# A change to a kernel

A Trainium2 kernel in raw Bass. Each change is traced through the code before it is run; then its result is given, and at the end why.

## The inputs

The reference program's inputs, by name, type and shape:

~~~text
L0_attn_hidden: float32 [4, 512, 256]
L0_attn_time_decay: float32 [256]
L0_attn_time_first: float32 [256]
L0_attn_time_mix_key: float32 [1, 1, 256]
L0_attn_time_mix_value: float32 [1, 1, 256]
L0_attn_time_mix_receptance: float32 [1, 1, 256]
L0_attn_Wk: float32 [256, 256]
L0_attn_Wv: float32 [256, 256]
L0_attn_Wr: float32 [256, 256]
L0_attn_Wo: float32 [256, 256]
L0_ffn_w_router: float32 [16, 256]
L0_ffn_w_gate: float32 [16, 256, 256]
L0_ffn_w_up: float32 [16, 256, 256]
L0_ffn_w_down: float32 [16, 256, 256]
~~~

## The kernel

This version passes the check below. Parts that the changes do not touch are left out, as marked.

~~~python
import concourse.bass as bass
from concourse import mybir
from contextlib import ExitStack
BATCH, SEQ, D = 4, 512, 256
E, TOPK = 16, 4
P = 128
C = D // P
TOK = BATCH * SEQ
T = TOK // P
TB = SEQ // P
ROWS = TOK * TOPK
UNIT = 2 * P
LEVELS = ROWS // (E * P)
# ... lines 14 to 21 stand in the diff
IDLE = LEVELS
IDLE_ROW = E * PLACE + LEVELS * P
ODD = 2 * E * PLACE
GROUPS = T // 2
# ... lines 26 to 32 stand in the diff
    ALU = mybir.AluOpType
# ... lines 34 to 45 stand in the diff
            return ctx.enter_context(nc.sbuf_tensor(name, shape, dt))
        def sem(name):
            return ctx.enter_context(nc.semaphore(name))
        wdn = sb("wdn", [P, C, E, D])
        wgu = sb("wgu", [P, E, C, 2 * D])
        kv = sb("kv", [P, 2, C, TOK])
        kT, vT = kv[:, 0], kv[:, 1]
        y4 = kv[:, :, :, :].rearrange("p a c n -> p (a c) n")
        rT = sb("rT", [P, C, TOK])
        woT = sb("woT", [P, C, D])
        ident = sb("ident", [P, P])
        vec = sb("vec", [P, 5 * C])
# ... lines 58 to 66 stand in the diff
        XG = 4
# ... lines 68 to 74 stand in the diff
            return arena[:, at[0] - n:at[0]]
        xnT = carve(XNT).rearrange("p (c b s) -> p c b s", c=C, b=BATCH)
# ... lines 77 to 86 stand in the diff
        num = carve(SEQ + 1)
        den = carve(SEQ + 1)
        args = carve(3 * SEQ).rearrange("p (a s) -> p a s", a=3)
# ... lines 90 to 105 stand in the diff
                n *= s
            v = scr_of[0][:, scr_at[0]:scr_at[0] + n]
            scr_at[0] += n
            assert scr_at[0] <= scr_end[0]
            if len(shape) == 1:
                return v
            names = "abc"[:len(shape)]
            return v.rearrange(f"p ({' '.join(names)}) -> p {' '.join(names)}", **dict(zip(names, shape)))
# ... lines 114 to 119 left out
        base = [scratch(E) for _ in range(BATCH + 1)]
# ... lines 121 to 126 left out
        before, ones = (scratch(P // 2).bitcast(f16) for _ in range(2))
        by_expert = scratch(2, E)
        spill_end, spill = (by_expert[:, n, :] for n in range(2))
# ... lines 130 to 136 stand in the diff
        sel = sel_flat.rearrange("p (t e) -> p t e", t=T)
        rsum, rinv, wsum, winv = (scratch(T) for _ in range(4))
# ... lines 139 to 145 left out
        ps = ctx.enter_context(nc.psum_tensor("ps", [P, 8, 512], f32))
        B_XT, B_G, B_HT, B_Y, B_R = 0, 1, 5, 6, 7
        XT_BANK = [B_XT, B_HT]
        LAST_Y_BANK = [(B_Y, B_XT), (B_HT, B_G)]
        XN_BANK = [(B_XT, B_Y), (B_HT, B_G + 3)]
        logits = ps[:, B_R, 0:T * E].rearrange("p (t e) -> p t e", t=T)
# ... lines 152 to 165 stand in the diff
        xn_ready = [sem(f"xn_ready{b}") for b in range(BATCH)]
        xnt_psum, xnt_ready = sem("xnt_psum"), sem("xnt_ready")
        zcol = sem("zcol")
        mix_ready = sem("mix_ready")
        decay_ready = sem("decay_ready")
        proj_psum, proj_out = sem("proj_psum"), sem("proj_out")
        logits_ready, z_ready, ez_ready = sem("logits_ready"), sem("z_ready"), sem("ez_ready")
        sel_ready, count_ready = sem("sel_ready"), sem("count_ready")
        place_ready, due_known = sem("place_ready"), sem("due_known")
        x_out = [sem(f"x_out{i}") for i in range(4)]
        tiles_out = sem("tiles_out")
        slots_known, weights_ready = sem("slots_known"), sem("weights_ready")
# ... lines 178 to 184 stand in the diff
        last_y_psum, last_y_ready = sem("last_y_psum"), sem("last_y_ready")
        args_ready, exps_ready = sem("args_ready"), sem("exps_ready")
# ... lines 187 to 193 stand in the diff
            sem("acc_ready"), sem("silu_ready"), sem("s_psum"), sem("s_ready"), sem("res_ready"))
        ffn_times_s = sem("ffn_times_s")
        AGAIN = range(GROUPS, 2 * GROUPS - 1)
        def finished(m):
            return m + (1 if m < GROUPS - 1 else 2)
        def uses(m):
            return 1 + m // RINGS
# ... lines 201 to 205 left out
        def tiles(i):
            if i < E // 2:
                return [(2 * i % (E // 2) + j, 2 * i // (E // 2)) for j in range(2)]
            if i < E:
                return [(i, j) for j in range(2)]
            return [(2 * i % E + j, 2 * i // E) for j in range(2)]
        def experts(i):
            return tuple(e for e, _ in tiles(i))
# ... lines 214 to 227 stand in the diff
            def level(k):
                if k < BLOCKS:
                    with eng.If(blocks > FIRST // 2 + k):
                        body(FIRST + 2 * k)
                        body(FIRST + 2 * k + 1)
                        level(k + 1)
            level(0)
# ... lines 235 to 241 left out
        order = [(n, part) for p in range(PIECES)
                 for n, parts in ((p, USES), (p + 1, ARGS), (p, ENDS)) if n < PIECES for part in parts]
        spent, whole = 0.0, sum(US[part] for _, part in order)
# ... lines 245 to 267 left out
        def _(sp):
            for b in range(BATCH):
                sp.dma_start(x_sb[:, b * TB:(b + 1) * TB, :], x_v[:, b]).then_inc(x_in_s[b], 16)
            sp.dma_start(woT[:, :, :], woT_in.rearrange("(c p) n -> p c n", p=P)).then_inc(wo_in, 16)
            sp.dma_start(wdn[:, :, :, :].rearrange("p c e n -> p (c e n)"), wd_in).then_inc(wdn_in, 16)
            for k in range(2):
                ee = slice(k * LEVELS, (k + 1) * LEVELS)
# ... lines 275 to 310 stand in the diff
                sp.dma_start(out_v[:, tiles_of(m)], acc[:, q].rearrange("p (t n) -> p t n", t=2)).then_inc(out_stored[q], 16)
            sp.wait_ge(due_known, 1)
            for level in range(2):
                tiles_due = sp.value_load(due[0:1, level:level + 1], min_val=1, max_val=T)
                sp.wait_ge(tiles_out, tiles_due)
                if level == 0:
# ... lines 317 to 320 left out
                    sp.wait_ge(mix_ready, BATCH * 3)
                    load(2)
                    load(3)
# ... lines 324 to 369 stand in the diff
            for m in range(RINGS, GROUPS):
                sp.wait_ge(out_stored[m % RINGS], 16 * ring_uses(m))
# ... lines 372 to 377 stand in the diff
        @block.gpsimd
        def _(pool):
            done = [0]
            def link(ins):
                done[0] += 1
                ins.then_inc(pool_step, 1)
                pool.wait_ge(pool_step, done[0])
            link(pool.memset(ident[:, :], 0.0))
            pool.affine_select(out=ident[:, :], in_=ident[:, :], compare_op=ALU.not_equal, fill=1.0,
                               base=0, pattern=[[-1, P]], channel_multiplier=1).then_inc(consts, 1)
            pool.memset(mhalf, -0.5).then_inc(consts, 1)
            link(pool.memset(keep, 1.0))
            pool.memset(keep[:, :, 0:1], 0.0).then_inc(consts, 1)
            pool.memset(ones, 1.0).then_inc(consts, 1)
            pool.memset(ones16, 1.0).then_inc(consts, 1)
            link(pool.memset(before, 1.0))
            pool.affine_select(out=before, in_=before, compare_op=ALU.is_gt, fill=0.0,
                               base=0, pattern=[[1, P]], channel_multiplier=-1).then_inc(consts, 1)
# ... lines 396 to 402 stand in the diff
            for b in range(BATCH):
                t = slice(b * TB, (b + 1) * TB)
# ... lines 405 to 408 left out
            def tile_stored(t):
                pool.wait_ge(x_out[t % 4], 16 * TOPK * (t // 4 + 1))
                pool.sem_inc(tiles_out, 1)
# ... lines 412 to 463 stand in the diff
                act.dma_start(dst, src).then_inc(route_in, 16)
            for w, src in enumerate((wkT_in, wvT_in, wrT_in)):
                act.dma_start(wT[w], src.rearrange("(c p) n -> p c n", p=P)).then_inc(proj_in, 16)
            def load_experts(i):
                act.wait_ge(more_known, 1)
                act.wait_ge(up_psum, i - E // 2 + 1 if i < NEED + 4 else i - 3)
                for a in range(2):
                    n = 2 * (i - NEED) + a
                    expert = act.value_load(more_expert[0:1, n:n + 1], min_val=0, max_val=E - 1)
                    act.dma_start(wgu[:, more_spaces(i)[a]].rearrange("p c n -> p (c n)"),
                                  wgu_in[bass.ds(expert, 1)].rearrange("a p n -> p (a n)")).then_inc(more_loaded[i % 4], 16)
# ... lines 475 to 510 left out
            for b in range(BATCH):
                for w in range(3):
                    for c in range(C):
# ... lines 514 to 519 left out
                        else:
                            nc.scalar.copy(dst, src).then_inc(proj_out, 1)
# ... lines 522 to 526 left out
            def evac_x(i):
                act.wait_ge(xt_psum, i + 1)
                wait(act, up_psum, i - 1)
                nc.scalar.copy(xTg[:, i % 2].rearrange("p c t -> p (c t)"), ps[:, XT_BANK[i % 2], :]).then_inc(xt_ready, 1)
            def silu(i, par):
# ... lines 532 to 541 stand in the diff
            def silu_acc(m):
                act.wait_ge(acc_ready, finished(m))
                nc.scalar.activation(acc[:, m % RINGS, :], acc[:, m % RINGS, :], ACT.Silu).then_inc(silu_ready, 1)
            def begin(i):
# ... lines 546 to 557 left out
                if i == 2:
# ... lines 559 to 571 stand in the diff
                end(units - 1)
# ... lines 573 to 579 stand in the diff
            def optional_from(units):
                if units == NP:
                    drain(units)
                    return
                if units == FIRST:
                    with act.If(blocks > units // 2):
                        two_more(units)
                    with act.Else():
                        drain(units)
                else:
                    with act.If(blocks <= units // 2):
                        drain(units)
                    with act.Else():
                        two_more(units)
            def two_more(units):
                end(units - 1)
                begin(units)
                end(units)
                begin(units + 1)
                optional_from(units + 2)
            for i in range(FIRST):
# ... lines 601 to 607 stand in the diff
                    end(i)
            optional_from(FIRST)
# ... lines 610 to 615 left out
            for j in range(2):
                act.wait_ge(acc_ready, GROUPS + j)
# ... lines 618 to 623 left out
        def _(pe):
# ... lines 625 to 686 left out
            def between1(n):
                if n == 1:
# ... lines 689 to 695 stand in the diff
            project(2)
            count_ended()
            project(3)
            def transpose_x(i):
                pe.wait_ge(xg_in[i % XG], 32 * (i // XG + 1))
                wait(pe, xt_ready, i - 1)
# ... lines 702 to 706 left out
            def gate_up(i, par, spaces):
                pe.wait_ge(xt_ready, i + 1)
                pieces = [(spaces[0], 0, UNIT)] if spaces[0] == spaces[1] else [(e, a * P, P) for a, e in enumerate(spaces)]
                for half, free, done in ((0, sg_ready, gate_psum), (1, h_ready, up_psum)):
                    wait(pe, free, i - 1)
                    for e, first, n in pieces:
                        for h in range(C):
                            at_n = half * D + h * P
# ... lines 715 to 772 left out
            def drain(units):
                end(units - 1)
                gate_up_more(units - 1)
                for n in range(2):
                    down_last(n, units - 2 + n, n, down_weights(units - 2 + n))
                for n in range(LATE_S, GROUPS):
                    project_out(n, LATE_S_BANK[n - LATE_S])
            def optional_from(units):
                if units == NP:
                    drain(units)
                    return
                if units == FIRST:
                    with pe.If(blocks > units // 2):
                        two_more(units)
                    with pe.Else():
                        drain(units)
                else:
                    with pe.If(blocks <= units // 2):
                        drain(units)
                    with pe.Else():
                        two_more(units)
            def two_more(units):
                end(units - 1)
                begin(units)
                end(units)
                begin(units + 1)
                optional_from(units + 2)
            for i in range(FIRST):
                if i == 1:
                    pe.wait_ge(proj_out, BATCH * 3 * C)
# ... lines 803 to 809 stand in the diff
            optional_from(FIRST)
        @block.vector
        def _(dve):
            V = nc.vector
            done = [0]
            def link(ins):
                done[0] += 1
                ins.then_inc(dve_step, 1)
                dve.wait_ge(dve_step, done[0])
            def inner(a, n=E):
                return a.unsqueeze(2).to_broadcast([a.shape[0], a.shape[1], n])
# ... lines 821 to 868 left out
            flat = lambda a: a.rearrange("p a b -> p (a b)")
# ... lines 870 to 872 left out
            def choose(b):
                tt = slice(b * TB, (b + 1) * TB)
# ... lines 875 to 888 left out
                V.tensor_tensor(sel[:, tt], gt[:, tt], eq[:, tt], ALU.add).then_inc(sel_ready, 1)
            dve.wait_ge(consts, N_CONSTS)
            dve.wait_ge(decay_ready, 1)
            V.tensor_scalar(decay[:, :], decay[:, :], -1.0, None, ALU.mult)
            over = lambda a, n=TB: a.unsqueeze(1).to_broadcast([P, n, E])
            def places_of(b):
                tt = slice(b * TB, (b + 1) * TB)
# ... lines 896 to 905 stand in the diff
                for level in range(2):
                    ins = V.tensor_tensor(below[0:1, level], pos[0:1].rearrange("p t e -> p e t"),
# ... lines 908 to 927 left out
            dve.wait_ge(sel_ready, BATCH)
            V.tensor_tensor(z, lg, inner(m8[:, :, 0]), ALU.subtract).then_inc(z_ready, 1)
# ... lines 930 to 934 left out
            by_slot = lambda a: a.unsqueeze(2).to_broadcast([P, T, TOPK, E])
            def row_weights():
# ... lines 937 to 944 stand in the diff
                link(V.tensor_tensor(wsel, prob, sel, ALU.mult))
                link(V.tensor_reduce(wsum, wsel, X, ALU.add))
                link(V.reciprocal(winv, wsum))
                link(V.tensor_tensor(coef, wsel, inner(winv), ALU.mult))
# ... lines 949 to 954 stand in the diff
                link(V.tensor_scalar(ntr, ntilei, ODD - P, None, ALU.bitwise_and))
                link(V.tensor_scalar(spill, ntr, float(-LEVELS * P), 0.0, ALU.add, ALU.max))
# ... lines 957 to 960 left out
                V.tensor_scalar(ended[:, 1], ended[:, 0], of_expert[:, 1:2], None, ALU.mult).then_inc(ended_ready, 1)
            def due_in_time():
# ... lines 963 to 965 left out
                link(V.tensor_reduce(late_f, most, X, ALU.max))
# ... lines 967 to 985 stand in the diff
                link(V.tensor_scalar(c, c, 1, None, ALU.logical_shift_right))
# ... lines 987 to 992 stand in the diff
            mixed(2, 2)
# ... lines 994 to 998 left out
            def hidden(i, par):
                dve.wait_ge(sg_ready, i + 1)
                dve.wait_ge(up_psum, i + 1)
# ... lines 1002 to 1007 stand in the diff
                k, v, r = kT[:, c, cols], vT[:, c, cols], rT[:, c, cols]
                w, first = decay[:, c:c + 1], vec[:, C + c:C + c + 1]
# ... lines 1010 to 1040 left out
                elif part == "end":
                    link(V.tensor_tensor(ta, ta, tb, ALU.mult))
# ... lines 1043 to 1051 stand in the diff
                        t = 2 * g + j
                        a, y = acc[:, q, j * D:(j + 1) * D], y4[:, k, (2 * q + j) * D:(2 * q + j + 1) * D]
# ... lines 1054 to 1059 left out
                ins.then_inc(acc_ready, 1)
            def gated(m):
                q, g = m % RINGS, m % GROUPS
                dve.wait_ge(silu_ready, finished(m))
# ... lines 1064 to 1066 left out
                dve.wait_ge(xre_in[q], 16 * uses(m))
                V.tensor_tensor(acc[:, q], acc[:, q], xre[:, q], ALU.add).then_inc(res_ready, 1)
            more_tiles()
# ... lines 1070 to 1076 stand in the diff
                for m in GATED_AT.get(i, ()):
                    gated(m)
# ... lines 1079 to 1089 stand in the diff
            gated(5)
            gated(6)
            last = GROUPS - 1
            q = last % RINGS
            dve.wait_ge(out_stored[q], 16 * ring_uses(last - RINGS))
            def last_tile(j, slots=range(TOPK)):
# ... lines 1096 to 1102 stand in the diff
                    else:
                        ins = V.scalar_tensor_tensor(out=a, in0=y, scalar=coef4[:, t, k:k + 1], in1=a, op0=ALU.mult, op1=ALU.add)
                    if k < TOPK - 1:
                        link(ins)
                    else:
                        ins.then_inc(acc_ready, 1)
            def last_gated(j):
                dve.wait_ge(silu_ready, last + j + 1)
                dve.wait_ge(s_ready, GROUPS)
                a = acc[:, q, j * D:(j + 1) * D]
                link(V.tensor_tensor(a, a, rT[:, j, 2 * last * P:2 * (last + 1) * P], ALU.mult))
# ... lines 1114 to 1122 stand in the diff
                    summed(m)
                    gated(m)
# ... lines 1125 to 1147 left out
~~~

## The check

Each version is built for the chip and then run in the instruction-level simulator with its race detector on. The run must end, and the outputs must be finite and agree with the reference within bounds. A version can fail by a data race, a semaphore race, a deadlock, NaN or inf, wrong values, a read of memory that it has not written, or a refusal by the build. The simulator fills memory that was never written with NaN and refuses most reads of bytes that still belong to an earlier tile.

## Change 1, to the kernel above

~~~diff
--- before.py
+++ after.py
@@ -14,8 +14,10 @@
 NEED = LEVELS * E // 2
 MORE = 3 * 16
 FIRST = NEED + 2
-LAG = 6
-LEAVING = 2 * (NEED + LAG - FIRST)
+ROW = D + E
+SLOTS = 6
+WIDE = 3 * SLOTS
+JUNK = 1 + ROWS
 NP = NEED + MORE // 2
 BLOCKS = (NP - FIRST) // 2
 PLACE = TOK + P
@@ -26,7 +28,7 @@
 LN_EPS = 1e-5
 NEG_INF = -1e38
 AHEAD_MAX = 34.5
-assert LEVELS == 4 and NEED == 32 and C == 2 and NP % 2 == 0
+assert LEVELS == 4 and NEED == 32 and C == 2 and NP % 2 == 0 and WIDE < FIRST - 2
 def rwkv_times_moe(nc, x_in, vec_in, wkT_in, wvT_in, wrT_in, woT_in, wrouT_in, wgu_in, wd_in, out):
     f32, i32 = mybir.dt.float32, mybir.dt.int32
     f16 = mybir.dt.float16
@@ -34,12 +36,12 @@
     ACT = mybir.ActivationFunctionType
     X = mybir.AxisListType.X
     places = IDLE_ROW + IDLE * P
-    x_rows = nc.dram_tensor("x_rows", [places, D], f32, kind="Internal").ap()
-    y_rows = nc.dram_tensor("y_rows", [places, D], f32, kind="Internal").ap()
+    x_rows = nc.dram_tensor("x_rows", [places, ROW], f32, kind="Internal").ap()
+    y_tok = nc.dram_tensor("y_tok", [JUNK + P, D], f32, kind="Internal").ap()
     x_v = x_in.rearrange("b (t p) d -> p b t d", p=P)
     out_order = lambda a: a.rearrange("b (t p) d -> p (b t) d", p=P)
     out_v = out_order(out)
-    y_bits = y_rows.bitcast(i32)
+    y_groups = y_tok.bitcast(i32)[1:JUNK].rearrange("(p t s) d -> p t s d", t=T, s=TOPK)
     ctx = ExitStack()
     with ctx:
         def sb(name, shape, dt=f32):
@@ -58,9 +60,13 @@
         decay = sb("decay", [P, C])
         place = sb("place", [P, T, TOPK], i32)
         row_end = sb("row_end", [1, E], i32)
-        zeros = sb("zeros", [P, D])
+        zeros = sb("zeros", [P, ROW])
         more_expert = sb("more_expert", [1, MORE], i32)
-        more_row = sb("more_row", [1, LEAVING + MORE], i32)
+        more_row = sb("more_row", [1, MORE], i32)
+        more_of = sb("more_of", [P, MORE])
+        beyond = sb("beyond", [P, LEVELS, E])
+        junk = sb("junk", [P, 1])
+        by_e = sb("by_e", [P, E])
         due = sb("due", [1, 2], i32)
         used = sb("used", [1, 12], i32)
         coef4 = sb("coef4", [P, T, TOPK])
@@ -68,7 +74,7 @@
         XNT = C * BATCH * (SEQ + 1)
         MIXN = C * SEQ
         RINGS = 4
-        arena = sb("arena", [P, XNT + 6 * MIXN + 3 * C * D + 2 * D])
+        arena = sb("arena", [P, XNT + 6 * MIXN + 3 * C * D + 2 * D + 607])
         at = [0]
         def carve(n):
             at[0] += n
@@ -77,10 +83,16 @@
         mix = [[carve(MIXN).rearrange("p (c s) -> p c s", c=C) for _ in range(3)] for _ in range(2)]
         wT = [carve(C * D).rearrange("p (c n) -> p c n", c=C) for _ in range(3)]
         at[0] = 0
-        xg_own = carve(2 * 2 * D).rearrange("p (b j n) -> p b j n", b=2, j=2)
+        unit_rows = lambda: carve(2 * ROW).rearrange("p (j n) -> p j n", j=2)
+        xg_first = unit_rows()
         xTg = carve(2 * C * UNIT).rearrange("p (b c t) -> p b c t", b=2, c=C)
+        send_at = carve(2 * NP).bitcast(i32).rearrange("p (u j) -> p u j", j=2)
+        picked = carve(2 * E).rearrange("p (j e) -> p j e", j=2)
+        sent, unsent = carve(2), carve(2)
+        at[0] = XNT // 2
+        xg = [xg_first] + [unit_rows() for _ in range(XG - 1)]
+        assert at[0] <= XNT
         sg = carve(2 * C * UNIT).rearrange("p (b n) -> p b n", b=2)
-        xg_mid = carve(2 * 2 * D).rearrange("p (b j n) -> p b j n", b=2, j=2)
         hT = carve(2 * C * UNIT).rearrange("p (b h t) -> p b h t", b=2, h=C)
         ysb = carve(2 * 2 * D).rearrange("p (b j n) -> p b j n", b=2, j=2)
         mrun = carve(SEQ + 1)
@@ -90,16 +102,19 @@
         ta = carve(SEQ)
         tb = carve(SEQ)
         xre = carve(RINGS * 2 * D).rearrange("p (q n) -> p q n", q=RINGS)
-        xg = [xg_own[:, 0], xg_own[:, 1], xg_mid[:, 0], xg_mid[:, 1]]
-        assert len(xg) == XG
         wrou = sb("wrou", [P, C, E])
-        x_sb = wgu[:, E - LEVELS:E].rearrange("p e c n -> p (e c n)").rearrange("p (t n) -> p t n", n=D)
+        not_first = wgu[:, E // 2:].rearrange("p e c n -> p (e c n)")
+        x_at = E // 2 * C * 2 * D - T * ROW
+        x_row = not_first[:, x_at:].rearrange("p (t n) -> p t n", n=ROW)
+        x_sb, to_rows = x_row[:, :, 0:D], x_row[:, :, D:ROW].bitcast(i32)
         LATE = RINGS * 2 * D
         late = sb("late", [P, LATE])
         acc = late[:, :].rearrange("p (q n) -> p q n", q=RINGS)
         lgT = vT[0:E, 1, :].rearrange("e (b s) -> e b s", b=BATCH)
-        scr_of = [wgu[:, E - 2 * LEVELS:E - LEVELS].rearrange("p e c n -> p (e c n)")]
-        scr_at, scr_end = [0], [T * D]
+        y_at = [ysb[:, 0], ysb[:, 1]] + [acc[:, q].rearrange("p (j n) -> p j n", j=2) for q in range(RINGS)]
+        assert len(y_at) == SLOTS
+        scr_of = [not_first]
+        scr_at, scr_end = [0], [x_at]
         def scratch(*shape):
             n = 1
             for s in shape:
@@ -130,7 +145,7 @@
         on_diag, of_expert = scratch(2, E)[0:E], scratch(2)[0:E]
         ended = scratch(2 * MORE // 2).bitcast(f16)[0:E, :].rearrange("e (q n) -> e q n", q=2)
         iota_more, row_base, skipped = (scratch(MORE) for _ in range(3))
-        leaving_rows = scratch(LEAVING)
+        row_at, rows_upto = scratch(T), scratch(LEVELS, E)
         scr_of[0], scr_at[0], scr_end[0] = late, 0, LATE
         prob, slot, keep, z = (scratch(T, E) for _ in range(4))
         sel_flat = scratch(T * E // 2).bitcast(f16)
@@ -152,14 +167,14 @@
         LG_BANK = [B_G, B_G + 1, B_XT, B_Y]
         COUNT_BANK = [B_HT, B_XT, B_Y, B_HT]
         prefix = [ps[:, COUNT_BANK[b], 0:(TB + 1) * E].rearrange("p (t e) -> p t e", t=TB + 1) for b in range(BATCH)]
-        more_ps = ps[0:1, B_R, 0:2 * MORE].rearrange("p (q n) -> p q n", q=2)
+        more_ps = ps[:, B_R, 0:2 * MORE].rearrange("p (q n) -> p q n", q=2)
         x_in_s = [sem(f"x_in{b}") for b in range(BATCH)]
         route_in, proj_in, wo_in = sem("route_in"), sem("proj_in"), sem("wo_in")
         wgu_in_s, wdn_in = [sem(f"wgu_in{i}") for i in range(2 + E // 2)], sem("wdn_in")
         more_loaded = [sem(f"more_loaded{i}") for i in range(4)]
         zeros_ready, zeros_stored, ends_known = sem("zeros_ready"), sem("zeros_stored"), sem("ends_known")
         consts = sem("consts")
-        N_CONSTS = 13
+        N_CONSTS = 16
         var_ready, rstd_ready, nbias_ready = sem("var_ready"), sem("rstd_ready"), sem("nbias_ready")
         lg_psum, lg_ready, lg_copied = sem("lg_psum"), sem("lg_ready"), sem("lg_copied")
         unmix_ready, shift_ready = sem("unmix_ready"), sem("shift_ready")
@@ -178,7 +193,8 @@
         ended_ready, more_psum, more_known = sem("ended_ready"), sem("more_psum"), sem("more_known")
         pool_turn = sem("pool_turn")
         xg_in = [sem(f"xg_in{i}") for i in range(XG)]
-        y_out = [sem(f"y_out{i}") for i in range(2)]
+        send_known = sem("send_known")
+        y_out = [sem(f"y_out{i}") for i in range(SLOTS)]
         xt_psum, xt_ready = sem("xt_psum"), sem("xt_ready")
         gate_psum, up_psum, sg_ready, h_ready = sem("gate_psum"), sem("up_psum"), sem("sg_ready"), sem("h_ready")
         y_psum, y_ready = sem("y_psum"), sem("y_ready")
@@ -187,7 +203,7 @@
         wkv_ready = sem("wkv_ready")
         dve_step, pool_step = sem("dve_step"), sem("pool_step")
         y_in = [sem(f"y_in{i}") for i in range(RINGS)]
-        y_last_in = [sem(f"y_last_in{i}") for i in range(2 * TOPK)]
+        y_last_in = [sem(f"y_last_in{i}") for i in range(4)]
         xre_in = [sem(f"xre_in{i}") for i in range(RINGS)]
         out_stored = [sem(f"out_stored{i}") for i in range(RINGS)]
         acc_ready, silu_ready, s_psum, s_ready, res_ready = (
@@ -214,14 +230,17 @@
         def rows(i, j):
             e, level = tiles(i)[j]
             return e * PLACE + level * P
+        def slot_of(i):
+            return i % SLOTS if i < WIDE else i % 2
+        def sent_before(i, slot):
+            return 32 * sum(slot_of(n) == slot for n in range(i))
         def more_spaces(i):
             return 2 * (i % 4), 2 * (i % 4) + 1
         def wait(eng, s, value):
             if not isinstance(value, int) or value > 0:
                 eng.wait_ge(s, value)
         def units_used(eng):
-            return (eng.value_load(used[0:1, 0:1], min_val=FIRST // 2, max_val=NP // 2),
-                    eng.value_load(used[0:1, 1:2], min_val=FIRST - LAG, max_val=NP - LAG))
+            return eng.value_load(used[0:1, 0:1], min_val=FIRST // 2, max_val=NP // 2)
         def again(eng):
             return eng.value_load(used[0:1, 5:6], min_val=0, max_val=1)
         def optional(eng, blocks, body):
@@ -275,36 +294,43 @@
                 sp.dma_start(wgu[:, ee].rearrange("p e c n -> p e (c n)"),
                              wgu_in[ee].rearrange("e p n -> p e n")).then_inc(wgu_in_s[k], 16)
             sp.wait_ge(zeros_ready, 1)
-            sp.dma_start(x_rows[IDLE_ROW:].rearrange("(p t) d -> p t d", p=P), zeros[:, :].unsqueeze(1).to_broadcast([P, IDLE, D])
+            sp.dma_start(x_rows[IDLE_ROW:].rearrange("(p t) d -> p t d", p=P), zeros[:, :].unsqueeze(1).to_broadcast([P, IDLE, ROW])
                          ).then_inc(zeros_stored, 16)
             sp.wait_ge(ends_known, 1)
             for e in range(E):
                 end = sp.value_load(row_end[0:1, e:e + 1], min_val=0, max_val=E * PLACE - P)
                 sp.dma_start(x_rows[bass.ds(end, P), :], zeros[:, :]).then_inc(zeros_stored, 16)
+            def rows_free(i):
+                wait(sp, xt_psum, i - XG + 1)
+                wait(sp, send_known, i - XG + 1)
             def load(i):
-                wait(sp, xt_psum, i - XG + 1)
+                rows_free(i)
                 for j in range(2):
                     sp.dma_start(xg[i % XG][:, j, :], x_rows[rows(i, j):rows(i, j) + P, :]).then_inc(xg_in[i % XG], 16)
-            def store_y(i):
-                sp.wait_ge(y_ready, i + 1)
+            def load_more(i):
+                rows_free(i)
                 for j in range(2):
-                    sp.dma_start(y_rows[rows(i, j):rows(i, j) + P, :], ysb[:, i % 2, j, :]).then_inc(y_out[i % 2], 16)
-            def tile_row(n):
-                return sp.value_load(more_row[0:1, n], min_val=LEVELS * P, max_val=places - P)
-            def load_more(i):
-                wait(sp, xt_psum, i - XG + 1)
-                for j in range(2):
-                    n = LEAVING + 2 * (i - NEED) + j
-                    row = tile_row(slice(n, n + 1))
+                    n = 2 * (i - NEED) + j
+                    row = sp.value_load(more_row[0:1, n:n + 1], min_val=LEVELS * P, max_val=places - P)
                     sp.dma_start(xg[i % XG][:, j, :], x_rows[bass.ds(row, P), :]).then_inc(xg_in[i % XG], 16)
-            def store_more(ready, value, par, j, row):
-                sp.wait_ge(ready, value)
-                sp.dma_start(y_rows[bass.ds(row, P), :], ysb[:, par, j, :]).then_inc(y_out[par], 16)
             def load_x(m):
                 q = m % RINGS
                 if m >= RINGS:
                     sp.wait_ge(res_ready, finished(m - RINGS))
                 sp.dma_start(xre[:, q].rearrange("p (t n) -> p t n", t=2), out_order(x_in)[:, tiles_of(m)]).then_inc(xre_in[q], 16)
+            def rows_ready(units):
+                for n in range(SLOTS):
+                    sp.wait_ge(y_out[n], sent_before(units, n))
+            def y_ring(q):
+                return y4[:, :, 2 * q * D:2 * (q + 1) * D].bitcast(i32).rearrange("p s (t d) -> p t s d", t=2)
+            def load_y(m):
+                q = m % RINGS
+                if m < RINGS:
+                    sp.wait_ge(wkv_ready, C * (q + 1))
+                else:
+                    sp.wait_ge(acc_ready, finished(m - RINGS))
+                for j in range(2):
+                    sp.dma_start(y_ring(q)[:, j], y_groups[:, 2 * (m % GROUPS) + j]).then_inc(y_in[q], 16)
             def store(m):
                 q = m % RINGS
                 sp.wait_ge(res_ready, finished(m))
@@ -324,46 +350,42 @@
                     sp.wait_ge(slots_known, 1)
                     sp.wait_ge(more_known, 1)
                     once_more = again(sp)
-                    first = sp.value_load(used[0:1, 6:7], min_val=0, max_val=2 * (NP - FIRST))
+                    all_sent = sp.value_load(used[0:1, 3:4], min_val=32 * (FIRST - WIDE) // 2, max_val=32 * NP // 2)
+            Y_AT = {24: 0, 25: 1, 26: 2, 29: 3, 30: 4}
             for i in range(XG, NEED):
                 if i == E:
                     sp.wait_ge(tiles_out, T)
                 load(i)
-                if i >= LAG:
-                    store_y(i - LAG)
                 if i == E // 2:
                     sp.wait_ge(proj_out, BATCH * 3 * C)
                     for m in range(RINGS):
                         load_x(m)
+                if i in Y_AT:
+                    rows_ready(E if Y_AT[i] < 3 else E * 3 // 2)
+                    load_y(Y_AT[i])
             load_more(NEED)
-            store_y(NEED - LAG)
             store(0)
             load_x(RINGS)
             load_more(NEED + 1)
-            store_y(NEED - LAG + 1)
-            def step(i):
-                load_more(i)
-                for j in range(2):
-                    n = 2 * (i - FIRST) + j
-                    store_more(y_ready, i - LAG + 1, i % 2, j, tile_row(slice(n, n + 1)))
-            blocks, low = units_used(sp)
-            optional(sp, blocks, step)
-            last_rows = [tile_row(bass.ds(first + n, 1)) for n in range(2 * LAG - 4, 2 * LAG)]
-            for n in range(LAG):
-                par = (FIRST - LAG + n) % 2
-                for j in range(2):
-                    row = tile_row(bass.ds(first + (2 * n + j), 1)) if n < LAG - 2 else last_rows[2 * (n - LAG + 2) + j]
-                    if n < LAG - 2:
-                        store_more(y_ready, low + n + 1, par, j, row)
-                    else:
-                        store_more(last_y_ready, 2 * (n - LAG + 2) + j + 1, par, j, row)
-                if 0 < n <= 3:
-                    store(n)
-                    load_x(n + RINGS)
+            blocks = units_used(sp)
+            optional(sp, blocks, load_more)
+            for m in range(1, 4):
+                store(m)
+                load_x(m + RINGS)
+            rows_ready(NEED)
+            load_y(5)
+            load_y(6)
+            last = GROUPS - 1
+            q = last % RINGS
+            sp.wait_ge(acc_ready, finished(last - RINGS))
+            for par in range(2):
+                sp.wait_ge(y_out[par], all_sent)
+            for j in range(2):
+                for n in range(2):
+                    k = slice(2 * n, 2 * n + 2)
+                    sp.dma_start(y_ring(q)[:, j, k], y_groups[:, 2 * last + j, k]).then_inc(y_last_in[2 * j + n], 16)
             for m in range(4, 7):
                 store(m)
-            last = GROUPS - 1
-            q = last % RINGS
             for j in range(2):
                 sp.wait_ge(res_ready, last + j + 1)
                 sp.dma_start(out_v[:, 2 * last + j, :], acc[:, q, j * D:(j + 1) * D]).then_inc(out_stored[q], 16)
@@ -372,6 +394,7 @@
             with sp.If(once_more > 0):
                 for m in AGAIN:
                     load_x(m)
+                    load_y(m)
                     store(m)
                 for m in AGAIN[-RINGS:]:
                     sp.wait_ge(out_stored[m % RINGS], 16 * ring_uses(m))
@@ -396,7 +419,8 @@
             for dst, pattern, first, chan in ((iota_more, [[P, MORE]], 0, 0), (row_base, [[P, MORE]], LEVELS * P, 1),
                                               (srow, [[1, TOPK]], 1, 0), (most_due, [[P, 3]], 2 * P, 0),
                                               (base[0], [[PLACE, E]], 1, 0), (limits, [[P, 2], [PLACE, E]], P + 1, 0),
-                                              (leaving_rows, [[PLACE, LEAVING]], (E - LEAVING) * PLACE + (LEVELS - 1) * P, 0)):
+                                              (row_at, [[TOPK, T]], 0, T * TOPK), (rows_upto, [[P, LEVELS], [PLACE, E]], 1, 1),
+                                              (junk[:, :], [[0, 1]], JUNK, 1), (by_e[:, :], [[1, E]], 0, 0)):
                 pool.iota(dst, pattern, base=first, channel_multiplier=chan,
                           allow_small_or_imprecise_dtypes=True).then_inc(consts, 1)
             pool.wait_ge(consts, N_CONSTS)
@@ -412,52 +436,53 @@
             for t in range(T):
                 pool.wait_ge(place_ready, t // TB + 1)
                 for s in range(TOPK):
-                    pool.indirect_dma_start(out=x_rows, in_=x_sb[:, t, :], in_offset=None,
+                    pool.indirect_dma_start(out=x_rows, in_=x_row[:, t, :], in_offset=None,
                                             out_offset=bass.IndirectOffsetOnAxis(ap=place[:, t, s:s + 1], axis=0),
                                             bounds_check=last_row, oob_is_err=False).then_inc(x_out[t % 4], 16)
                     if s == TOPK // 2 - 1 and t > 1:
                         tile_stored(t - 2)
             tile_stored(T - 2)
             tile_stored(T - 1)
-            def rows_ready(units):
-                for par in range(2):
-                    pool.wait_ge(y_out[par], units)
-            def load_slot(q, j, t, k, done):
-                at_n = (2 * q + j) * D
-                pool.indirect_dma_start(out=y4[:, k, at_n:at_n + D].bitcast(i32), out_offset=None, in_=y_bits,
-                                        in_offset=bass.IndirectOffsetOnAxis(ap=place[:, t, TOPK - 1 - k:TOPK - k], axis=0)
-                                        ).then_inc(done, 16)
-            def load_rows(m):
-                q = m % RINGS
-                if m < RINGS:
-                    pool.wait_ge(wkv_ready, C * (q + 1))
+            last_y_row = pool.to_reg(JUNK + P - 1)
+            def send_tile(i, j):
+                pool.indirect_dma_start(out=y_tok, in_=y_at[slot_of(i)][:, j, :], in_offset=None,
+                                        out_offset=bass.IndirectOffsetOnAxis(ap=send_at[:, i, j:j + 1], axis=0),
+                                        bounds_check=last_y_row, oob_is_err=False).then_inc(y_out[slot_of(i)], 16)
+            def send(i):
+                pool.wait_ge(send_known, i + 1)
+                pool.wait_ge(y_ready, i + 1)
+                for j in range(2):
+                    send_tile(i, j)
+            def drain(units):
+                pool.wait_ge(send_known, units)
+                for n in range(2):
+                    for j in range(2):
+                        pool.wait_ge(last_y_ready, 2 * n + j + 1)
+                        send_tile(units - 2 + n, j)
+            def optional_from(units):
+                if units == NP:
+                    drain(units)
+                    return
+                if units == FIRST:
+                    with pool.If(blocks > units // 2):
+                        two_more(units)
+                    with pool.Else():
+                        drain(units)
                 else:
-                    pool.wait_ge(acc_ready, finished(m - RINGS))
-                for j in range(2):
-                    for k in range(TOPK):
-                        load_slot(q, j, 2 * (m % GROUPS) + j, k, y_in[q])
-            rows_ready(32 * (E // 2))
-            for m in range(3):
-                load_rows(m)
-            rows_ready(32 * (E * 3 // 4))
-            load_rows(3)
-            load_rows(4)
-            pool.wait_ge(slots_known, 1)
-            scattered = pool.value_load(used[0:1, 3:4], min_val=32 * (FIRST // 2), max_val=32 * (NP // 2))
-            once_more = again(pool)
-            rows_ready(32 * (NEED // 2))
-            load_rows(5)
-            load_rows(6)
-            last = GROUPS - 1
-            pool.wait_ge(acc_ready, finished(last - RINGS))
-            for par in range(2):
-                pool.wait_ge(y_out[par], scattered)
-            for j in range(2):
-                for k in range(TOPK):
-                    load_slot(last % RINGS, j, 2 * last + j, k, y_last_in[TOPK * j + k])
-            with pool.If(once_more > 0):
-                for m in AGAIN:
-                    load_rows(m)
+                    with pool.If(blocks <= units // 2):
+                        drain(units)
+                    with pool.Else():
+                        two_more(units)
+            def two_more(units):
+                send(units - 2)
+                send(units - 1)
+                optional_from(units + 2)
+            for i in range(FIRST - 2):
+                send(i)
+                if i == E:
+                    pool.wait_ge(slots_known, 1)
+                    blocks = units_used(pool)
+            optional_from(FIRST)
         @block.scalar
         def _(act):
             for dst, src in ((vec[:, :], vec_in), (wrou[:, :, :], wrouT_in.rearrange("(c p) n -> p c n", p=P))):
@@ -532,10 +557,12 @@
                 act.wait_ge(gate_psum, i + 1)
                 wait(act, h_ready, i - 1)
                 nc.scalar.activation(sg[:, par], ps[:, B_G + 2 * par, :], ACT.Silu).then_inc(sg_ready, 1)
-            def evac_y(i, par, scattered):
+            def evac_y(i):
                 act.wait_ge(y_psum, i + 1)
-                wait(act, y_out[par], scattered)
-                nc.scalar.copy(ysb[:, par].rearrange("p j n -> p (j n)"), ps[:, B_Y, :]).then_inc(y_ready, 1)
+                if i == 2:
+                    act.wait_ge(weights_ready, 1)
+                wait(act, y_out[slot_of(i)], sent_before(i, slot_of(i)))
+                nc.scalar.copy(y_at[slot_of(i)].rearrange("p j n -> p (j n)"), ps[:, B_Y, :]).then_inc(y_ready, 1)
             def evac_s(n, bank=B_R):
                 act.wait_ge(s_psum, n + 1)
                 nc.scalar.copy(rT[:, :, 2 * n * P:2 * (n + 1) * P], ps[:, bank, :].rearrange("p (c s) -> p c s", c=C)).then_inc(s_ready, 1)
@@ -559,13 +586,15 @@
                     act.wait_ge(more_known, 1)
                 if i == E // 2:
                     act.wait_ge(tiles_out, T)
+                if i == 1 + LEVELS:
+                    act.wait_ge(tiles_out, 1)
                 if 2 <= i < 2 + LEVELS:
                     load_expert(E // 2 + i - 2)
                 elif E // 2 <= i < E // 2 + LEVELS:
                     load_expert(i + LEVELS)
             def end(i):
                 if i > 1:
-                    evac_y(i - 2, i % 2, 32 * ((i - 2) // 2))
+                    evac_y(i - 2)
                 if i in S_AT:
                     evac_s(S_AT[i])
             def drain(units):
@@ -573,7 +602,7 @@
                 silu(units - 1, (units - 1) % 2)
                 for n in range(2):
                     par = n % 2
-                    act.wait_ge(y_out[par], 32 * (units // 2 - 1))
+                    act.wait_ge(y_out[par], sent_before(units - 2, par))
                     for j in range(2):
                         act.wait_ge(last_y_psum, 2 * n + j + 1)
                         nc.scalar.copy(ysb[:, par, j, :], ps[:, LAST_Y_BANK[n][j], j * D:(j + 1) * D]).then_inc(last_y_ready, 1)
@@ -601,7 +630,7 @@
                 begin(i)
                 if i == NEED - 2:
                     act.wait_ge(slots_known, 1)
-                    blocks, _ = units_used(act)
+                    blocks = units_used(act)
                     once_more = again(act)
                     loads = [act.value_load(used[0:1, n:n + 1], min_val=32, max_val=32 * (NP - NEED) // 4) for n in (11, 7)]
                 if i < FIRST - 1:
@@ -689,7 +718,7 @@
                     count_rows(3)
             def count_ended():
                 pe.wait_ge(ended_ready, 1)
-                nc.tensor.matmul(more_ps, ones[0:E, 0:1], ended, start=True, stop=True).then_inc(more_psum, 1)
+                nc.tensor.matmul(more_ps, ones[0:E, :], ended, start=True, stop=True).then_inc(more_psum, 1)
             count_rows(0)
             project(0, between0)
             project(1, between1)
@@ -803,7 +832,7 @@
                 if i == NEED - 2:
                     pe.wait_ge(more_known, 1)
                     pe.wait_ge(slots_known, 1)
-                    blocks, _ = units_used(pe)
+                    blocks = units_used(pe)
                 begin(i)
                 if i < FIRST - 1:
                     end(i)
@@ -896,10 +925,12 @@
                 dve.wait_ge(count_ready, b + 1)
                 V.tensor_tensor(pos[:, tt], prefix[b][:, 0:TB, :], over(base[b]), ALU.add)
                 link(V.tensor_tensor(base[b + 1], prefix[b][:, TB, :], base[b], ALU.add))
+                V.tensor_tensor_scan(flat(slot[:, tt]), flat(keep[:, tt]), flat(sel[:, tt]), 0.0, ALU.mult, ALU.add)
                 link(V.tensor_tensor(chosen_pos[:, tt], pos[:, tt], sel[:, tt], ALU.mult))
                 for t in range(b * TB, (b + 1) * TB):
                     ins = V.max(k8[:, t, :], chosen_pos[:, t, :])
                 link(ins)
+                V.tensor_tensor(to_rows[:, tt], slot[:, tt], inner(row_at[:, tt]), ALU.add)
                 V.tensor_scalar(place[:, tt, :], k8[:, tt, 0:TOPK], -1.0, None, ALU.add).then_inc(place_ready, 1)
             def levels_due():
                 V.tensor_scalar(row_end[:, :], base[BATCH][0:1], -1.0, None, ALU.add).then_inc(ends_known, 1)
@@ -937,8 +968,7 @@
                 dve.wait_ge(ez_ready, 1)
                 dve.wait_ge(proj_psum, (BATCH - 1) * 3 * C)
                 V.tensor_reduce(rsum, prob, X, ALU.add)
-                link(V.tensor_tensor_scan(flat(slot), flat(keep), flat(sel), 0.0, ALU.mult, ALU.add))
-                V.tensor_tensor(slot, slot, sel, ALU.mult)
+                link(V.tensor_tensor(slot, slot, sel, ALU.mult))
                 link(V.reciprocal(rinv, rsum))
                 V.tensor_tensor(eq4, by_slot(slot), srow.unsqueeze(1).unsqueeze(3).to_broadcast([P, T, TOPK, E]), ALU.is_equal)
                 link(V.tensor_tensor(prob, prob, inner(rinv), ALU.mult))
@@ -949,6 +979,9 @@
                 late4 = late_prod.rearrange("p t (s e) -> p t s e", s=TOPK)
                 link(V.tensor_tensor(late4, eq4, by_slot(coef), ALU.mult))
                 V.tensor_reduce(coef4[:, :, :], late4, X, ALU.add).then_inc(weights_ready, 1)
+            def rows_beyond():
+                link(V.tensor_tensor(beyond[:, :, :], rows_upto, over(base[BATCH], LEVELS), ALU.is_ge))
+                V.tensor_scalar(beyond[:, :, :], beyond[:, :, :], junk[:, 0:1], None, ALU.mult)
             def ended_before():
                 link(V.tensor_tensor(totals, base[BATCH], base[0], ALU.subtract))
                 link(V.tensor_scalar(ntilei, totals, float(P - 1), None, ALU.add))
@@ -967,19 +1000,18 @@
                 V.tensor_copy(used[:, 5:6], late_f)
             def more_tiles():
                 dve.wait_ge(more_psum, 1)
-                V.tensor_scalar(more_expert[:, :], more_ps[:, 0, :], float(E - 1), None, ALU.min)
-                V.tensor_copy(more_row[:, 0:LEAVING], leaving_rows[0:1])
-                link(V.tensor_tensor(skipped[0:1], row_base[0:1], more_ps[:, 1, :], ALU.subtract))
-                V.scalar_tensor_tensor(out=more_row[:, LEAVING:], in0=more_ps[:, 0, :], scalar=float(PLACE), in1=skipped[0:1],
+                V.tensor_copy(more_of[:, :], more_ps[:, 0, :])
+                V.tensor_scalar(more_expert[:, :], more_ps[0:1, 0, :], float(E - 1), None, ALU.min)
+                link(V.tensor_tensor(skipped[0:1], row_base[0:1], more_ps[0:1, 1, :], ALU.subtract))
+                V.scalar_tensor_tensor(out=more_row[:, :], in0=more_ps[0:1, 0, :], scalar=float(PLACE), in1=skipped[0:1],
                                        op0=ALU.mult, op1=ALU.add).then_inc(more_known, 1)
             def slots_done():
                 half, a, b, c = used[:, 0:1], used[:, 9:10], used[:, 10:11], endi
                 link(V.tensor_scalar(endf, spill_end[0:1, E - 1:E], 1.0 / P, float(2 * NEED + 3), ALU.mult, ALU.add))
                 link(V.tensor_scalar(endi, endf, float(2 * FIRST), None, ALU.max))
                 link(V.tensor_scalar(half, endi, 2, None, ALU.logical_shift_right))
-                V.tensor_scalar(used[:, 1:2], half, 2, -LAG, ALU.mult, ALU.add)
-                V.tensor_scalar(used[:, 3:4], half, 32, None, ALU.mult)
-                V.tensor_scalar(used[:, 6:7], half, 4, -2 * FIRST, ALU.mult, ALU.add)
+                V.tensor_scalar(used[:, 1:2], half, 2, -4, ALU.mult, ALU.add)
+                V.tensor_scalar(used[:, 3:4], half, 32, 32 * (WIDE // SLOTS - WIDE // 2), ALU.mult, ALU.add)
                 link(V.tensor_scalar(a, half, -(NEED // 2 - 1), None, ALU.add))
                 link(V.tensor_scalar(b, a, 1, None, ALU.logical_shift_right))
                 link(V.tensor_scalar(c, half, -(NEED // 2 - 2), None, ALU.add))
@@ -987,6 +1019,7 @@
                 V.tensor_scalar(used[:, 11:12], c, (NP - NEED) // 4, 32, ALU.min, ALU.mult)
                 V.tensor_scalar(used[:, 7:8], b, 32, None, ALU.mult).then_inc(slots_known, 1)
             mixed(2, 0)
+            rows_beyond()
             ended_before()
             mixed(2, 1)
             due_in_time()
@@ -1002,6 +1035,25 @@
                 wait(dve, y_psum, i - 1)
                 V.tensor_tensor(hT[:, par].rearrange("p h t -> p (h t)"), sg[:, par], ps[:, B_G + 2 * par + 1, :],
                                 ALU.mult).then_inc(h_ready, 1)
+            def send_rows(i):
+                dve.wait_ge(xg_in[i % XG], 32 * (i // XG + 1))
+                marks = xg[i % XG].bitcast(i32)
+                if i < NEED:
+                    (e, level), (e1, level1) = tiles(i)
+                    flat_marks = marks.rearrange("p j n -> p (j n)")
+                    last = beyond[:, level, e:e + 2] if level == level1 else beyond[:, 0:2, e]
+                    V.tensor_tensor(send_at[:, i, :], flat_marks[:, D + e:ROW + D + e1 + 1:ROW + e1 - e], last,
+                                    ALU.max).then_inc(send_known, 1)
+                    return
+                for j in range(2):
+                    n = 2 * (i - NEED) + j
+                    ins = V.scalar_tensor_tensor(out=picked[:, j], in0=by_e[:, :], scalar=more_of[:, n:n + 1], in1=marks[:, j, D:ROW],
+                                                 op0=ALU.is_equal, op1=ALU.mult)
+                link(ins)
+                link(V.tensor_reduce(sent, picked, X, ALU.add))
+                link(V.scalar_tensor_tensor(out=unsent, in0=sent, scalar=0.0, in1=junk[:, 0:1].to_broadcast([P, 2]),
+                                            op0=ALU.is_equal, op1=ALU.mult))
+                V.tensor_tensor(send_at[:, i, :], sent, unsent, ALU.add).then_inc(send_known, 1)
             def wkv(o, c, part):
                 piece = o * C + c
                 cols = slice(o * SEQ, (o + 1) * SEQ)
@@ -1043,9 +1095,11 @@
                     V.tensor_tensor(r, ta, r, ALU.mult).then_inc(wkv_ready, 1)
             def summed(m):
                 q = m % RINGS
-                dve.wait_ge(y_in[q], 2 * TOPK * 16 * (uses(m) - (m >= GROUPS and q == RINGS - 1)))
+                dve.wait_ge(y_in[q], 2 * 16 * (uses(m) - (m >= GROUPS and q == RINGS - 1)))
                 if m >= RINGS:
                     dve.wait_ge(out_stored[q], 16 * ring_uses(m - RINGS))
+                else:
+                    dve.wait_ge(y_out[2 + q], sent_before(WIDE, 2 + q))
                 g = m % GROUPS
                 for k in range(TOPK):
                     for j in range(2):
@@ -1070,7 +1124,10 @@
             dve.wait_ge(proj_out, BATCH * 3 * C)
             for part in ARGS:
                 wkv(0, 0, part)
+            send_rows(0)
+            send_rows(1)
             for i in range(FIRST - 2):
+                send_rows(i + 2)
                 hidden(i, i % 2)
                 for piece, part in WKV_AT.get(i, ()):
                     wkv(piece // C, piece % C, part)
@@ -1079,11 +1136,15 @@
                 for m in SUMMED_AT.get(i, ()):
                     summed(m)
             dve.wait_ge(slots_known, 1)
-            blocks, low = units_used(dve)
+            blocks = units_used(dve)
+            low = dve.value_load(used[0:1, 1:2], min_val=FIRST - 4, max_val=NP - 4)
             once_more = again(dve)
-            optional(dve, blocks, lambda i: hidden(i - 2, i % 2))
-            hidden(low + LAG - 2, FIRST % 2)
-            hidden(low + LAG - 1, (FIRST - 1) % 2)
+            def next_unit(i):
+                send_rows(i)
+                hidden(i - 2, i % 2)
+            optional(dve, blocks, next_unit)
+            hidden(low + 2, FIRST % 2)
+            hidden(low + 3, (FIRST - 1) % 2)
             summed(5)
             gated(4)
             summed(6)
@@ -1096,7 +1157,8 @@
                 t = 2 * last + j
                 a = acc[:, q, j * D:(j + 1) * D]
                 for k in slots:
-                    dve.wait_ge(y_last_in[TOPK * j + k], 16)
+                    if k % 2 == 0:
+                        dve.wait_ge(y_last_in[2 * j + k // 2], 16)
                     y = y4[:, k, (2 * q + j) * D:(2 * q + j + 1) * D]
                     if k == 0:
                         ins = V.tensor_scalar(a, y, coef4[:, t, 0:1], None, ALU.mult)
@@ -1114,9 +1176,9 @@
                 dve.wait_ge(xre_in[q], 16 * uses(last))
                 V.tensor_tensor(a, a, xre[:, q, j * D:(j + 1) * D], ALU.add).then_inc(res_ready, 1)
             last_tile(0)
-            last_tile(1, range(TOPK - 1))
+            last_tile(1, range(2))
             last_gated(0)
-            last_tile(1, range(TOPK - 1, TOPK))
+            last_tile(1, range(2, TOPK))
             last_gated(1)
             with dve.If(once_more > 0):
                 for m in AGAIN:
~~~

### Trace

1. Hunks in order.
   - Constants: ROW=272, SLOTS=6, WIDE=18, JUNK=8193. LAG and LEAVING go.
   - DRAM: `x_rows` gets 272 columns. `y_rows` becomes `y_tok` [8321, 256].
   - SBUF: `zeros` widens; `more_of`, `beyond`, `junk` and `by_e` are new; the arena grows by 607 columns and is carved anew.
   - `x_row` moves within `wgu` and the scratch limit falls; `y_at` takes four slots from `acc`.
   - `more_ps` covers 128 partitions; N_CONSTS is 16; `send_known`, six `y_out` and four `y_last_in` are declared.
   - SP loses the y stores and gains `load_y`. Pool loses the gathers and gains `send`.
   - ACT: `evac_y` by slot, a `tiles_out` wait. PE: `ones[0:E, :]`. DVE: an earlier scan, `to_rows`, `rows_beyond`, `send_rows`, changed `used` fields.

2. Does SBUF fit? Bytes per partition: wdn 32768, wgu 65536, kv 32768, rT 16384, woT 2048, ident 512, vec 40, decay 8, place 256, row_end 64, zeros 1088, more_expert, more_row and more_of 576, beyond 256, junk 4, by_e 64, due 8, used 48, coef4 256, arena 51612, wrou 128, late 8192. The sum is 212616, against about 208 KiB = 212992. Rounding each tensor up to 32 bytes adds about 120. It fits narrowly.

3. Arena: 4104+6144+1536+512+607 = 12903 columns. The second carve goes xg_first 544, xTg 1568, send_at 1680, picked 1712, sent/unsent 1716. From 2052 three xg reach 3684, at most 4104. Then sg 4708, hT 5732, ysb 6756, three of 513 to 8295, args 9831, ta and tb 10855, xre 12903. It ends exactly.

4. Do loads 0 and 1 overwrite live `xnT`? The old pair covered columns 0 to 1023, batches 0 and 1 of c=0. The new ones cover 0 to 543 and 2052 to 2595: batches 0 and 1 of c=0 and of c=1. The first wait is in left-out lines, but the batches touched are the same. Loads 2 and 3 follow `mix_ready` 12. `send_at` is written after `proj_out`.

5. `x_at` = 8192-4352 = 3840. Expert 11 occupies 3072 to 4095 and touches tile 0 of `x_row`. It loads at i=5, where `act.wait_ge(tiles_out, 1)` was added; `tile_stored(0)` counts after `x_out[0]` reaches 64. Experts 12 and up wait for T. The scratch limit falls to 3840 while row_at and rows_upto add 80 and leaving_rows gives 8; the total cannot be formed here.

6. Constants: 13-1+4 = 16, as declared. `keep` is now read in `places_of`, after `dve.wait_ge(consts, N_CONSTS)`. `sel` is ordered through `count_ready`. The scan precedes two links before `to_rows` reads `slot`.

7. Marks: `row_at` = 64p+4t and the rank is 1 to 4, so destinations are 1 to 8192. `y_groups` starts at row 1 in (p t s), hence s = rank-1. `coef4` slot k belongs to rank k+1, and the old gather used `TOPK - 1 - k` of descending positions, the same order.

8. `send_rows(0)`: experts 0 and 1, level 0, columns D and ROW+D+1, step ROW+1, two elements. Unit 8: (8,0),(8,1), step ROW, `beyond[:, 0:2, 8]`. Unit 31: experts 14 and 15, level 3. `beyond` is true when the row is at or past the expert's count and gives 8193+p. Could unwritten rows aim a write at a good row? A zero mark gives junk by max; a mark whose bits read as int32 above `last_y_row` = 8320 passes the max, and `oob_is_err=False` drops it. Neither hits a token row.

9. Units from 32: `more_of` is needed on every partition. `ones[0:E, :]` gives a 128-row output and `V.tensor_copy(more_of...)` fills it. Expert 16 matches no `by_e`, so `sent` is 0 and `unsent` gives junk. Overflow rows past the end are zeros of full ROW width, assuming the unshown memset fills `zeros`. The links cover picked, sent and unsent.

10. `y_out` counts: slots 0 and 1 get units 0, 6, 12 / 1, 7, 13, then every second unit from 18. `sent_before(32, 0)` = 320; slot 2 has 96. For units = 2·half the total is 32(half-6), and `used[3]` holds 32·half-192. At 34 units both are 352. Can a wait be met by other increments? ACT waits for the slot's full earlier total before `y_ready`, and Pool sends after `y_ready`, so only one unit per slot is in flight.

11. Slots 2 to 5 lie in `late`. Unit 2's copy waits for `weights_ready`, and its y also needs DVE's `hidden(2)`, later in program order than the routing work. `summed(m)`, m<4, waits for `sent_before(18, 2+q)` = 96, so Pool's reads of `acc` are complete first.

12. `xg` reuse: SP now waits for both `xt_psum` and `send_known` at i-3. DVE issues `send_rows(i+2)` before `hidden(i)`. Can SP block? `load_y(0)` follows load(24) and needs `wkv_ready` 2; `load_y(3)` follows load(29) and needs 8, so all wkv pieces must end by about DVE iteration 27; `load_y(4)` needs `summed(0)`. WKV_AT and SUMMED_AT are left out. The old row stores placed y 23 at SP's i=29, which fits these positions. No cycle shows.

13. End: `load_y(5)` and `(6)` need 320 per even slot and earlier sums. The last loads need `all_sent`; four DMAs have four semaphores, each waited for at 16. DVE units are low+2 and low+3 = units-2, units-1. In AGAIN, m=8 waits for 96 after three pairs; m=11 for 64 after two. Pool's drain sends units-2 and units-1.

14. Are two DRAM writes unordered? Token rows are distinct across sends. Junk row 8193+p can be written by both tiles of a unit and by neighbouring units, with no wait between them. The Trainium skill, on DMA bandwidth and descriptors, says two DMAs on one queue are unordered, so the final junk bytes are undefined. `y_groups` ends before JUNK and nothing reads those rows. Inside one DMA the p offset keeps indices unique. Whether the detector reports such a pair cannot be settled from the lines. The early static `x_rows` loads beside the scatter already have the read-against-indirect-write shape of `load_y`.

15. Weighing: counts, addresses and slot reuse agree throughout. The riskiest new access is ACT's write of y into `acc`, closed by `weights_ready` and the `y_out[2 + q]` wait. Remaining doubts are the junk-row overlap and the unseen DVE schedule against `load_y` on SP. The forecast is a pass.

Verdict before the run: it passes the check (chance of passing: 70 in 100).

### Result

The version failed with a data race.

~~~text
RaceCondition: Single-core race (core 0)
WRITE(y_tok) without proper synchronization with prior op WRITE(y_tok) that updates y_out0 to 208, but this WRITE only waited on y_out0 >= 192. Both are SDMA packets (numbered per (queue, engine) ring, over the whole run, in the order their producers registered them): prior is packet #112 on SWDGE queue 0 (qPoolDynamic) engine 14; current is packet #114 on SWDGE queue 0 (qPoolDynamic) engine 14: same ring (engine 14), but no packet from #112 up to (not including) #114 carries DMB or WB, and a bit on the later packet itself orders nothing before it. Remedy: DMB or WB on the earlier packet (or o [cut]
Prior Instruction I-1647 :  PL DMACopy wait:S[y_ready]>=25 out=[dt.float32@y_tok_set:[[256, 8321], [1, 256]]] in=[dt.float32@arena_set+5732:[[12903, 128], [1, 256]], dt.int32@arena_set+1616:[[12903, 128], [1, 1]], R[Pool_val_8320_1537]] queue=qPoolDynamic mode=Copy oob_is_err=False cce_op=AluOpType.bypass single_packet=False ant_dge_precooked=False  update:S[y_out0]+=16
Current Instruction I-1651 :  PL DMACopy wait:S[y_ready]>=26 out=[dt.float32@y_tok_set:[[256, 8321], [1, 256]]] in=[dt.float32@arena_set+6244:[[12903, 128], [1, 256]], dt.int32@arena_set+1618:[[12903, 128], [1, 1]], R[Pool_val_8320_1537]] queue=qPoolDynamic mode=Copy oob_is_err=False cce_op=AluOpType.bypass single_packet=False ant_dge_precooked=False  update:S[y_out1]+=16
~~~

## Trying a fix

Step 14 named this overlap: I-1647 (unit 24, `y_out0` to 208) and I-1651 (unit 25) both write a row `8193+p` of `y_tok`, as packets #112 and #114. Lowering the shared bound in `send_tile` drops every unread junk row without waits, in `send` and `drain` alike.

~~~diff
--- before.py
+++ after.py
@@ -444,5 +444,5 @@
             tile_stored(T - 2)
             tile_stored(T - 1)
-            last_y_row = pool.to_reg(JUNK + P - 1)
+            last_y_row = pool.to_reg(JUNK - 1)
             def send_tile(i, j):
                 pool.indirect_dma_start(out=y_tok, in_=y_at[slot_of(i)][:, j, :], in_offset=None,
~~~

Token rows are 1 to 8192, so an inclusive bound of 8192 keeps them all, and 8193 upward is skipped under `oob_is_err=False`. The remaining destinations are distinct, and no count or space total changes. The risks are a skipped row that the detector still books as a write, and a later fault hidden so far, such as `load_y` against sends still in flight. The first seems unlikely, and a pass is expected. Chance of passing: 77 in 100.

The patched version deadlocked.

~~~text
DeadlockException: Deadlock detected!
simulate(): machine quiescent with 15 timeline(s) still parked — deadlock:
  Core 0: DVE waits for an instruction of its own.
  The program has branches, so an instruction said to be still to come may never run.
  Core 0: DVE is stuck at I-9297 (TensorScalarPtr, kernel.py:1111): dve_step (Sem187
~~~

### A second try, on top of the first

The write race on `y_tok` no longer shows; a deadlock that it hid does. The message, cut after Sem187, has DVE stuck at I-9297 on `dve_step`, likely in `summed(5)`. `link` counts in `done` while the code is built. `send_rows` calls it three times for each unit from 32, and `optional(dve, blocks, next_unit)` builds units 34 to 55 under nested branches. Units not run add nothing to `dve_step`, yet `done` includes their steps, up to 66, so the next link after the branches waits for too much. `send_rows` in `next_unit` set it off. The repair gives those steps a semaphore and counter of their own. Only a prefix of units runs and nothing after it waits there. `send` and `drain` use fixed unit counts and are sound.

~~~diff
--- before.py
+++ after.py
@@ -202,5 +202,5 @@
         args_ready, exps_ready = sem("args_ready"), sem("exps_ready")
         wkv_ready = sem("wkv_ready")
-        dve_step, pool_step = sem("dve_step"), sem("pool_step")
+        dve_step, pool_step, pick_step = sem("dve_step"), sem("pool_step"), sem("pick_step")
         y_in = [sem(f"y_in{i}") for i in range(RINGS)]
         y_last_in = [sem(f"y_last_in{i}") for i in range(4)]
@@ -1036,4 +1036,9 @@
                 V.tensor_tensor(hT[:, par].rearrange("p h t -> p (h t)"), sg[:, par], ps[:, B_G + 2 * par + 1, :],
                                 ALU.mult).then_inc(h_ready, 1)
+            picks = [0]
+            def pick_link(ins):
+                picks[0] += 1
+                ins.then_inc(pick_step, 1)
+                dve.wait_ge(pick_step, picks[0])
             def send_rows(i):
                 dve.wait_ge(xg_in[i % XG], 32 * (i // XG + 1))
@@ -1050,7 +1055,7 @@
                     ins = V.scalar_tensor_tensor(out=picked[:, j], in0=by_e[:, :], scalar=more_of[:, n:n + 1], in1=marks[:, j, D:ROW],
                                                  op0=ALU.is_equal, op1=ALU.mult)
-                link(ins)
-                link(V.tensor_reduce(sent, picked, X, ALU.add))
-                link(V.scalar_tensor_tensor(out=unsent, in0=sent, scalar=0.0, in1=junk[:, 0:1].to_broadcast([P, 2]),
+                pick_link(ins)
+                pick_link(V.tensor_reduce(sent, picked, X, ALU.add))
+                pick_link(V.scalar_tensor_tensor(out=unsent, in0=sent, scalar=0.0, in1=junk[:, 0:1].to_broadcast([P, 2]),
                                             op0=ALU.is_equal, op1=ALU.mult))
                 V.tensor_tensor(send_at[:, i, :], sent, unsent, ALU.add).then_inc(send_known, 1)
~~~

Each run executes a prefix of the units, so at every step `pick_step` equals the count built for it, at most 72, and `dve_step` again counts only steps that every run makes before the last branch. The waits between `picked`, `sent` and `unsent` stay the same. The costs are one more semaphore, which should fit, and no SBUF. A later fault in the tail, where `load_y(7)` waits for `all_sent`, may still be hidden; a pass is more likely. Chance of passing: 76 in 100.

The patched version passed the check.

The run bears out both causes: the write race and the deadlock are gone (the patched version was not run on a chip). The patch cures both and adds no order beyond what the change had; it gives up only the junk stores. The last 128 rows of `y_tok` now go unused, so `[JUNK + P, D]` could shrink. "where `load_y(7)` waits" is inexact: no such call exists; SP writes out group 7's four loads. Placing I-9297 in `summed(5)` guesses at left-out lines.

## Why change 1 failed

Two writes to one DRAM row need an order between them even on one ring, where a later write is not ordered after an earlier one; the Trainium skill, on DMA bandwidth and descriptors, has this rule. Before the change each tile was stored to rows of its own in `y_rows`, and no junk rows were shared between tiles. For this race only the checker objects: `y_groups` reads `[1:JUNK]`, so no junk byte reaches the output.

The second fault has its own rule: where only the waiting engine raises the semaphore, a count fixed at build time must not exceed what the run adds before the wait, on any path that leads to it, or the wait never ends. The optional DVE body was `hidden` alone, which calls no `link` in its printed lines. This hang would stop a chip too.

The trace in hindsight. Step 14 found the very overlap: "Junk row 8193+p can be written by both tiles of a unit and by neighbouring units, with no wait between them". It then treated unread bytes as a reason to doubt a report. The check as stated fails a version for a data race and makes no exception for bytes that are never read. The overlap found there should have decided the forecast.

Step 9 also stops short: "The links cover picked, sent and unsent" holds for the order within a unit that runs, but the step never asks what the links do in a unit that is skipped. So "counts, addresses and slot reuse agree throughout" in step 15 is false: the built count of `dve_step` does not agree with the run. The second run showed that hang once the race was gone. The patched version does not have it: `pick_step` is counted only by the units from 32 on, and skipped ones are always the last. A slip in step 13 had no effect on the result: "320 per even slot" should name slots 0 and 1, which both need 320, while slots 2 to 5 need 96.

To carry over. When a scatter sends unwanted rows to a dump area, check that every two DMAs that can be in flight together use different dump rows, or that the bounds check drops those rows, because this race detector does not ask whether the bytes are read. When code with a build-time step counter moves into a runtime `If`, check what later waits expect if the branch is skipped.
